# A change to a kernel

A Trainium2 kernel in raw Bass. Each change is traced through the code before it is run; then its result is given, and at the end why.

## The inputs

From the reference program:

~~~python
kernel_name = 'mk_lm_tower_d1_tok_ids256_r4_a9478b'
~~~

The reference program's inputs, by name, type and shape:

~~~text
x: int32 [128, 128]
L0_tok_emb_table: float32 [25001, 64]
L0_tok_geo_table: float32 [25001, 64]
L0_tok_visit_table: float32 [25001, 24]
L0_tok_w_item: float32 [64, 64]
L0_tok_b_item: float32 [64]
L0_tok_w_geo: float32 [64, 64]
L0_tok_b_geo: float32 [64]
L0_tok_w_visit: float32 [24, 64]
L0_tok_b_visit: float32 [64]
L0_tok_w_fuse: float32 [192, 64]
L0_tok_b_fuse: float32 [64]
L0_tok_ln_gamma: float32 [64]
L0_tok_ln_beta: float32 [64]
L0_attn_Wq: float32 [64, 64]
L0_attn_bq: float32 [64]
L0_attn_Wk: float32 [64, 64]
L0_attn_bk: float32 [64]
L0_attn_Wv: float32 [64, 64]
L0_attn_bv: float32 [64]
L0_attn_Wo: float32 [64, 64]
L0_attn_bo: float32 [64]
L0_ffn_attention_mask: float32 [8, 1, 1, 1024]
L0_ffn_wr: float32 [64, 1]
L0_ffn_br: float32 [1]
L0_ffn_w1: float32 [64, 256]
L0_ffn_b1: float32 [256]
L0_ffn_w2: float32 [256, 64]
L0_ffn_b2: float32 [64]
~~~

## The kernel

This version passes the check below. Parts that the changes do not touch are left out, as marked.

~~~python
from contextlib import ExitStack
import concourse.bass as bass
from concourse import mybir
F32 = mybir.dt.float32
F32R = mybir.dt.float32r
BF16 = mybir.dt.bfloat16
I32 = mybir.dt.int32
ALU = mybir.AluOpType
ACT = mybir.ActivationFunctionType
AX = mybir.AxisListType.X
P = 128
D = 64
VD = 24
FEAT = 2 * D + VD
HEADS = 4
HD = D // HEADS
VC = 32
HID = 4 * D
GB = 4
NG = P // GB
GT = GB * P
ROW = P // HEADS
KEEP = P // 2 - 1
LN_EPS = 1e-5
SCALE = HD ** -0.5
LOWEST = -3.0e38
FIRST = 4
TAIL = P - GB * 4
PARTS = ((0, TAIL), (TAIL, P))
DVE_SUMS = ((0, 16), (16, 8), (24, 8), (32, 8), (40, 8), (48, 8), (TAIL, 8), (P - GB, GB))
POOL_SUMS = ((56, 8), (64, 8), (72, 8), (80, 8), (88, 8), (96, 8), (104, 8), (TAIL + 8, 4))
ACT_SCALES = (1, 2, 3)
STORES = "PPPDDPPPPDDDDPDD"
_COLS = [
# ... lines 35 to 44 left out
PACKED = _at
def build(nc, ids, table, packed, out):
    with ExitStack() as ctx:
        def sb(name, shape, dt=F32):
            return ctx.enter_context(nc.sbuf_tensor(name, shape, dt))
        def sem(name):
            return ctx.enter_context(nc.semaphore(name))
        wt = sb("wt", [P, PACKED])
        w = {n: wt[:, a:b] for n, (a, b) in COL.items()}
        wo_part = sb("wo_part", [P, 3, D], BF16)
        wo_rest = sb("wo_rest", [P, 2, D])
        ident = w["ident"]
        ident_bf = sb("ident_bf", [P, P], BF16)
        ones = sb("ones", [P, P])
        g_tenth = sb("g_tenth", [P, D])
        b_tenth = sb("b_tenth", [P, D])
        ids_sb = sb("ids_sb", [P, P], I32)
        idx_all = sb("idx_all", [P, P], I32)
        valid = sb("valid", [P, P])
        R = sb("R", [P, P, D])
        Y = sb("Y", [P, P, D])
        W = sb("W", [P, P])
        idx = [sb(f"idx{p}", [P, GB], I32) for p in range(2)]
        G = [sb(f"G{p}", [P, GB, FEAT]) for p in range(2)]
        gv = sb("gv", [P, GB, VD])
        ig_in = sb("ig_in", [P, GT])
        vi_in = sb("vi_in", [P, P])
        cat = sb("cat", [P, GT])
        catv = sb("catv", [P, 2 * P])
        fused = sb("fused", [P, 2 * P])
        st1, st2, st3 = (sb(f"st{n}", [P, GB, 6]) for n in (1, 2, 3))
        mv1, mv2, mv3 = (sb(f"mv{n}", [P, GB, 2]) for n in (1, 2, 3))
        ve1, ve2, ve3 = (sb(f"ve{n}", [P, GB]) for n in (1, 2, 3))
        rs1, rs2, rs3 = (sb(f"rs{n}", [P, GB]) for n in (1, 2, 3))
        rm1 = sb("rm1", [P, GB])
        minus_half = sb("minus_half", [P, GB])
        c1 = sb("c1", [P, GB, D])
        t1 = sb("t1", [P, GB, D])
        s1 = sb("s1", [P, GB, D])
        u = sb("u", [P, GB, D])
        u0 = sb("u0", [P, GB, D])
        c2 = sb("c2", [P, GB, D])
        x2 = sb("x2", [P, GB, D])
        x2t = sb("x2t", [P, 2 * P])
        q_s = [sb(f"q_s{p}", [P, GT]) for p in range(2)]
        k_s = [sb(f"k_s{p}", [P, GT]) for p in range(2)]
        V = [sb(f"V{p}", [P, GB, HEADS, VC]) for p in range(2)]
        neg_max = sb("neg_max", [P, P])
        max_t = sb("max_t", [GB * HEADS, P])
        prob = sb("prob", [P, GB, HEADS, P])
        pv_t = sb("pv_t", [P, GT])
        rsum = sb("rsum", [P, GB, HEADS])
        o = sb("o", [P, GB, P], BF16)
        o_t = sb("o_t", [P, GT], BF16)
        c3 = sb("c3", [P, GB, D])
        x3 = sb("x3", [P, GB, D])
        x3t = sb("x3t", [P, 2 * P])
        xw = sb("xw", [P, GB, D])
        hid = sb("hid", [P, 2, GT])
        table_for = sb("table_for", [1, 2])
        wt_rank = sb("wt_rank", [P, P])
        left = sb("left", [P, P])
        top = sb("top", [P, 8])
        over = sb("over", [P, P])
        equal = sb("equal", [P, P])
        order = sb("order", [P, P])
        room = sb("room", [P, 1])
        coef_t = sb("coef_t", [P, P])
        coef = sb("coef", [P, P])
        psum = ctx.enter_context(nc.psum_tensor("psum", [P, 8, 512], F32))
        bank = [psum[:, n, :] for n in range(8)]
        ids_in = sem("ids_in")
        consts_in = sem("consts_in")
        consts_ready = sem("consts_ready")
        zeros_ready = sem("zeros_ready")
        ids_ready = sem("ids_ready")
        gathered = [sem(f"gathered{p}") for p in range(2)]
        S = {n: sem(n) for n in (
            "idx_ready", "gv_ready", "gt_ready", "vt_ready", "gt_out", "vt_out", "ig_ready",
            "vi_ready",
            "cat_ready", "catv_ready", "fu_ready", "fused_ready", "ft_ready",
            "st1_ready", "mv1_ready", "ve1_ready", "rs1_ready", "rm1_ready", "c1_ready", "t1_ready", "s1_ready", "c2_ready", "c3_ready",
            "u0_ready", "u_ready", "h1_ready", "st2_ready", "mv2_ready",
            "ve2_ready", "rs2_ready", "x2_ready",
            "xt_ready", "x2t_ready", "q_ready", "k_ready", "v_ready",
# ... lines 130 to 135 left out
        )}
        wT_ready, vector_step, coefT_ready, cT_ready, coef_ready = (
            sem(n) for n in ("wT_ready", "vector_step", "coefT_ready", "cT_ready", "coef_ready"))
        scaled, summed, pool_scaled, pool_summed = (
            sem(n) for n in ("scaled", "summed", "pool_scaled", "pool_summed"))
        act_scaled = sem("act_scaled")
        stored = sem("stored")
        passed = sem("passed")
        def wait(eng, name, per, g, k=None, alone=False):
            k = per if k is None else k
            if type(g) is int:
                if g < 0:
                    return
                if g >= NG:
                    g, k = NG - 1, per
            eng.wait_ge(S[name], g * per + k)
            if alone and type(g) is not int:
                eng.sem_inc(passed, 1)
        def ends(eng, name, per, g, k=None, alone=False):
            if type(g) is int:
                wait(eng, name, per, g, k, alone)
        def on(g):
            return type(g) is not int or 0 <= g < NG
        def of(tile, g):
            return tile[:, bass.ds(g * GB, GB)]
        def pipeline(eng, step, ahead=2):
            turns = (NG - ahead - FIRST) // 2
            for i in range(-2, FIRST):
                step(i, i % 2, i // 2)
            with eng.Fori(0, turns) as t:
                for odd in range(2):
                    step(t * 2 + (FIRST + odd), odd, t + FIRST // 2)
            for i in range(FIRST + 2 * turns, NG - 2):
                step(i, i % 2, i // 2)
        def late(i):
            return type(i) is int and i >= NG
        def ffn_bank(d):
            return 1 if late(d + 1) else 6
        Q_BANKS, K_BANKS = (3, 4), (1, 2)
        def two_banks(banks, part=0):
            first, last = banks
            return psum[:, first:last + 1, part * 2 * P:(part + 1) * 2 * P]
        def by_row(tile):
            return tile.rearrange("p (r n) -> p r n", r=2)
        def slot(s):
            at = s % 2 * 2 + s // 2
            return slice(at * P, (at + 1) * P), at
        def wo_bank(e):
            return bank[3] if late(e + 1) else bank[6]
        block = ctx.enter_context(nc.Block())
        @block.sync
        def _(sp):
            sp.dma_start(ids_sb[:, :], ids).then_inc(ids_in, 16)
            sp.dma_start(wt[:, :], packed).then_inc(consts_in, 16)
            sp.wait_ge(zeros_ready, 3)
            def step(i, odd, half):
                c = i
                if on(c):
                    wait(sp, "max_t_ready", 1, c)
                    sp.dma_start(q_s[odd][HD:P:ROW, :].rearrange("h (b q) -> h b q", b=GB),
                                 max_t[:, :]).then_inc(S["max_row_in"], 16)
            pipeline(sp, step)
            step(NG - 2, 0, NG // 2 - 1)
            step(NG - 1, 1, NG // 2 - 1)
            def store(first, count):
                sp.dma_start(out[first:first + count, :, :].rearrange("b t d -> t b d"),
                             R[:, first:first + count, :]).then_inc(stored, 16)
            n_dve = n_pool = 0
            for who in STORES:
                if who == "D":
                    sp.wait_ge(summed, n_dve + 1)
                    store(*DVE_SUMS[n_dve])
                    n_dve += 1
                else:
                    sp.wait_ge(pool_summed, n_pool + 1)
                    store(*POOL_SUMS[n_pool])
                    n_pool += 1
            sp.wait_ge(stored, 16 * len(STORES))
        @block.gpsimd
        def _(pool):
            def fetch(g, par):
                wait(pool, "idx_ready", 1, g, alone=True)
                wait(pool, "gt_ready", 1, g - 2, alone=True)
                wait(pool, "gv_ready", 1, g - 2, alone=True)
                wait(pool, "u_ready", 1, g - 2, alone=True)
                for b in range(GB):
                    pool.indirect_dma_start(
                        G[par][:, b, :], None, table,
                        bass.IndirectOffsetOnAxis(ap=idx[par][:, b:b + 1], axis=0),
                    ).then_inc(gathered[par], 16)
            def rstd(ve, rs, src, dst, g):
                wait(pool, src, 1, g, alone=True)
                pool.tensor_tensor(rs[:, :], ve[:, :], minus_half[:, :], ALU.pow
                                   ).then_inc(S[dst], 1)
            def base(g, par):
                wait(pool, "h1_ready", 1, g - 1, alone=True)
                pool.tensor_tensor(
                    u0[:, :, :], of(valid, g).unsqueeze(2).to_broadcast([P, GB, D]),
                    b_tenth[:, :].unsqueeze(1).to_broadcast([P, GB, D]), ALU.mult
                ).then_inc(S["u0_ready"], 1)
                wait(pool, "u0_ready", 1, g, alone=True)
                pool.tensor_tensor(u[:, :, :], u0[:, :, :], G[par][:, :, 0:D], ALU.add
                                   ).then_inc(S["u_ready"], 1)
            def visit(g, par, g_half):
                pool.wait_ge(gathered[par], g_half * 64 + 64)
                wait(pool, "vt_ready", 1, g - 1, alone=True)
                pool.tensor_copy(gv[:, :, :], G[par][:, :, 2 * D:FEAT]).then_inc(S["gv_ready"], 1)
            pool.wait_ge(ids_ready, 2)
            fetch(0, 0)
            pool.memset(minus_half[:, :], -0.5)
            pool.memset(neg_max[:, :], 0.0)
            pool.memset(o[:, :, :], 0.0).then_inc(zeros_ready, 1)
            pool.wait_ge(zeros_ready, 1)
            pool.memset(o[:, :, D:D + 1], 1.0).then_inc(zeros_ready, 1)
            for p in range(2):
                pool.memset(V[p][:, :, :, HD + 1:VC], 0.0)
                last = pool.memset(V[p][:, :, :, HD:HD + 1], 1.0)
            last.then_inc(zeros_ready, 1)
            visit(0, 0, 0)
            pool.wait_ge(consts_ready, 1)
            base(0, 0)
            def add_routed(n):
                first, count = POOL_SUMS[n]
                part = slice(first, first + count)
                pool.tensor_tensor(Y[:, part, :], Y[:, part, :],
                                   coef[:, part].unsqueeze(2).to_broadcast([P, count, D]),
                                   ALU.mult).then_inc(pool_scaled, 1)
                pool.wait_ge(pool_scaled, n + 1)
                pool.tensor_tensor(R[:, part, :], R[:, part, :], Y[:, part, :], ALU.add
                                   ).then_inc(pool_summed, 1)
            def weighted(d):
                wait(pool, "x3_ready", 1, d, alone=True)
                wait(pool, "w_ready", 1, d - 1, alone=True)
                pool.tensor_tensor(xw[:, :, :], x3[:, :, :],
                                   w["wr"].unsqueeze(1).to_broadcast([P, GB, D]), ALU.mult
                                   ).then_inc(S["xw_ready"], 1)
            def add_x3(d):
                wait(pool, "x3_ready", 1, d, alone=True)
                pool.tensor_tensor(of(R, d), of(R, d), x3[:, :, :], ALU.add
                                   ).then_inc(S["r_ready"], 1)
            def step(i, odd, half):
                a, d, nxt = i + 2, i - 2, i + 3
                if on(d):
                    rstd(ve3, rs3, "ve3_ready", "rs3_ready", d)
                if on(nxt):
                    fetch(nxt, 1 - odd)
                if on(a):
                    rstd(ve1, rs1, "ve1_ready", "rs1_ready", a)
                if on(nxt):
                    visit(nxt, 1 - odd, half + 1 + odd)
                if on(d):
                    weighted(d)
                if on(d):
                    add_x3(d)
                if on(nxt):
                    base(nxt, 1 - odd)
                if on(a):
                    rstd(ve2, rs2, "ve2_ready", "rs2_ready", a)
            pipeline(pool, step, ahead=3)
            rstd(ve3, rs3, "ve3_ready", "rs3_ready", NG - 4)
            weighted(NG - 4)
            add_x3(NG - 4)
            rstd(ve3, rs3, "ve3_ready", "rs3_ready", NG - 3)
            weighted(NG - 3)
            add_x3(NG - 3)
            pool.wait_ge(coef_ready, 1)
            wait(pool, "y_ready", 1, TAIL // GB - 1)
            add_routed(0)
            rstd(ve3, rs3, "ve3_ready", "rs3_ready", NG - 2)
            weighted(NG - 2)
            add_x3(NG - 2)
            add_routed(1)
            add_routed(2)
            rstd(ve3, rs3, "ve3_ready", "rs3_ready", NG - 1)
            weighted(NG - 1)
            add_x3(NG - 1)
            add_routed(3)
            add_routed(4)
            add_routed(5)
            add_routed(6)
            pool.wait_ge(coef_ready, 2)
            wait(pool, "y_ready", 1, NG - 2)
            add_routed(7)
        @block.scalar
        def _(act):
            def scale_routed(n):
                act.wait_ge(coef_ready, 1)
                wait(act, "y_ready", 1, TAIL // GB - 1)
                first, count = DVE_SUMS[n]
                for q in range(first, first + count):
                    last = act.activation(Y[:, q, :], Y[:, q, :], ACT.Copy, scale=coef[:, q:q + 1])
                last.then_inc(act_scaled, 1)
            act.wait_ge(consts_ready, 1)
            act.wait_ge(zeros_ready, 3)
            def exponentials(c, h):
                ends(act, "pv_ready", 1, c - 1)
                wait(act, "st_ready", HEADS, c, h + 1)
                act.activation(prob[:, :, h, :], bank[h].rearrange("p (b q) -> p b q", b=GB),
                               ACT.Exp, scale=SCALE).then_inc(S["prob_ready"], 1)
            def hidden(d, m):
                ends(act, "f2_ready", 1, d - 1)
                wait(act, "f1_ready", 4, d)
                act.activation(by_row(hid[:, m, :]), two_banks((ffn_bank(d), ffn_bank(d) + 1), m),
                               ACT.Gelu_apprx_tanh, bias=w["b_1"][:, m:m + 1]
                               ).then_inc(S["hid_ready"], 1)
            def gathered_out(a):
                wait(act, "gt_ready", 1, a)
                act.activation(ig_in[:, :], bank[4][:, :], ACT.Copy).then_inc(S["gt_out"], 1)
            def visits_out(a):
                wait(act, "vt_ready", 1, a)
                act.activation(vi_in[0:GB * VD, :], bank[5][0:GB * VD, 0:P], ACT.Copy
                               ).then_inc(S["vt_out"], 1)
            def item_geo(a):
                wait(act, "ig_ready", 1, a)
                act.activation(cat[:, :], bank[6][:, :], ACT.Gelu, bias=w["b_ig"]
                               ).then_inc(S["cat_ready"], 1)
            def visit(a):
                wait(act, "vi_ready", 1, a)
                act.activation(catv[:, :], bank[7][:, 0:2 * P], ACT.Gelu, bias=w["b_vi"]
                               ).then_inc(S["catv_ready"], 1)
            def values_out(e):
                wait(act, "pv_ready", 1, e)
                act.activation(pv_t[:, :], bank[5][:, :], ACT.Copy
                               ).then_inc(S["pvt_out"], 1)
            def x2_out(b):
                wait(act, "xt_ready", 1, b)
                ends(act, "v_ready", 1, b - 1)
                act.activation(x2t[:, :], bank[4][:, 0:2 * P], ACT.Copy).then_inc(S["x2t_ready"], 1)
            def fuse(a):
                wait(act, "fu_ready", 1, a)
                ends(act, "ft_ready", 1, a - 1)
                act.activation(fused[:, :], bank[6][:, 0:2 * P], ACT.Gelu, bias=w["b_fu"]
                               ).then_inc(S["fused_ready"], 1)
            def maxima_out(c):
                wait(act, "mt_ready", 1, c)
                ends(act, "max_row_in", 16, c - 1)
                act.activation(max_t[:, :], bank[0][0:GB * HEADS, 0:P], ACT.Copy
                               ).then_inc(S["max_t_ready"], 1)
            def x3_out(d):
                wait(act, "x3t_ready", 1, d)
                act.activation(x3t[:, :], bank[ffn_bank(d) + 1][:, 0:2 * P], ACT.Copy
                               ).then_inc(S["x3t_out"], 1)
            def load_for_ffn():
                act.activation(table_for[0:1, 0:1], ident[0:1, 0:1], ACT.Gelu_apprx_tanh)
            def queries_out(b, odd):
                wait(act, "q_ready", 2, b)
                ends(act, "st_ready", HEADS, b - 2)
                act.activation(by_row(q_s[1 - odd][:, :]), two_banks(Q_BANKS),
                               ACT.Identity, bias=w["b_q"]).then_inc(S["qs_ready"], 1)
            def load_for_exp():
                act.activation(table_for[0:1, 1:2], ident[0:1, 0:1], ACT.Exp)
            def step(i, odd, half):
                a, b, c, e, d = i + 2, i + 1, i, i - 1, i - 2
                if on(e):
                    exponentials(e, 2)
                if on(e):
                    exponentials(e, 3)
                if on(e):
                    exponentials(e, 0)
                if on(e):
                    exponentials(e, 1)
                if on(a):
                    gathered_out(a)
                if on(a):
                    visits_out(a)
                if on(a):
                    item_geo(a)
                if on(a):
                    visit(a)
                if on(e):
                    values_out(e)
                if on(b):
                    x2_out(b)
                if on(a):
                    fuse(a)
                if on(c):
                    maxima_out(c)
                if on(d):
                    x3_out(d)
                if on(d):
                    load_for_ffn()
                if on(b):
                    queries_out(b, odd)
                if on(d):
                    hidden(d, 0)
                if on(d):
                    hidden(d, 1)
            pipeline(act, step)
            exponentials(NG - 3, 2)
            exponentials(NG - 3, 3)
            exponentials(NG - 3, 0)
            exponentials(NG - 3, 1)
            values_out(NG - 3)
            x2_out(NG - 1)
            maxima_out(NG - 2)
            x3_out(NG - 4)
            load_for_ffn()
            queries_out(NG - 1, 0)
            hidden(NG - 4, 0)
            hidden(NG - 4, 1)
            exponentials(NG - 2, 2)
            exponentials(NG - 2, 3)
            exponentials(NG - 2, 0)
            exponentials(NG - 2, 1)
            x3_out(NG - 3)
            values_out(NG - 2)
            load_for_ffn()
            maxima_out(NG - 1)
            hidden(NG - 3, 0)
            hidden(NG - 3, 1)
            load_for_exp()
            exponentials(NG - 1, 0)
            exponentials(NG - 1, 1)
            exponentials(NG - 1, 2)
            exponentials(NG - 1, 3)
            values_out(NG - 1)
            x3_out(NG - 2)
            load_for_ffn()
            hidden(NG - 2, 0)
            hidden(NG - 2, 1)
            scale_routed(1)
            x3_out(NG - 1)
            scale_routed(2)
            hidden(NG - 1, 0)
            hidden(NG - 1, 1)
            scale_routed(3)
        @block.vector
        def _(dve):
            dve.wait_ge(ids_in, 16)
            dve.tensor_scalar(idx_all[:, :], ids_sb[:, :], 0, 25000, ALU.max, ALU.min
                              ).then_inc(ids_ready, 1)
            dve.tensor_scalar(valid[:, :], ids_sb[:, :], 0, None, ALU.not_equal
                              ).then_inc(ids_ready, 1)
            dve.wait_ge(ids_ready, 2)
            dve.tensor_copy(idx[0][:, :], of(idx_all, 0)).then_inc(S["idx_ready"], 1)
            dve.memset(ones[:, :], 1.0)
            dve.wait_ge(consts_in, 16)
            dve.tensor_copy(wo_part[:, 0, :], w["w_o"])
            dve.tensor_copy(ident_bf[:, :], ident)
            dve.tensor_scalar(g_tenth[:, :], w["gamma"], 0.1, None, ALU.mult)
            dve.tensor_scalar(b_tenth[:, :], w["beta"], 0.1, None, ALU.mult
                              ).then_inc(vector_step, 1)
            dve.wait_ge(vector_step, 1)
            dve.tensor_tensor(wo_rest[:, 0, :], w["w_o"], wo_part[:, 0, :], ALU.subtract
                              ).then_inc(vector_step, 1)
            dve.wait_ge(vector_step, 2)
            dve.tensor_copy(wo_part[:, 1, :], wo_rest[:, 0, :]).then_inc(vector_step, 1)
            dve.wait_ge(vector_step, 3)
            dve.tensor_tensor(wo_rest[:, 1, :], wo_rest[:, 0, :], wo_part[:, 1, :], ALU.subtract
                              ).then_inc(vector_step, 1)
            dve.wait_ge(vector_step, 4)
            dve.tensor_copy(wo_part[:, 2, :], wo_rest[:, 1, :]).then_inc(consts_ready, 1)
            setup_steps = 4
            dve.wait_ge(consts_ready, 1)
            dve.wait_ge(zeros_ready, 3)
            def stats(src, st, done, g):
                for b in range(GB):
                    last = dve.bn_stats(st[:, b, :], src(b))
                last.then_inc(S[done], 1)
            def means(st, mv, st_done, mv_done, g):
                wait(dve, st_done, 1, g, alone=True)
                for b in range(GB):
                    last = dve.bn_aggr(mv[:, b, :], st[:, b, :])
                last.then_inc(S[mv_done], 1)
            def variances(mv, ve, mv_done, ve_done, g):
                wait(dve, mv_done, 1, g)
                dve.tensor_scalar(ve[:, :], mv[:, :, 1], LN_EPS, None, ALU.add
                                  ).then_inc(S[ve_done], 1)
            def over_features(column):
                return column.unsqueeze(2).to_broadcast([P, GB, D])
            def center(dst, src, mv, done, g):
                wait(dve, "mv" + done[1:], 1, g)
                dve.tensor_tensor(dst[:, :, :], src, over_features(mv[:, :, 0]), ALU.subtract
                                  ).then_inc(S[done], 1)
            def scale(dst, src, rs, done):
                dve.tensor_tensor(dst[:, :, :], src[:, :, :], over_features(rs[:, :]), ALU.mult
                                  ).then_inc(S[done], 1)
            def kept(g):
                return lambda s: R[:, bass.ds(g * GB + s, 1), :].rearrange("p b d -> p (b d)")
            ft = bank[5][:, 0:GB * D].rearrange("p (b d) -> p b d", b=GB)
            n = [setup_steps]
            def done(ins):
                n[0] += 1
                ins.then_inc(vector_step, 1)
                dve.wait_ge(vector_step, n[0])
            def take_weights(part):
                rows = slice(0, PARTS[part][1] - PARTS[part][0])
                dve.wait_ge(wT_ready, part + 1)
                done(dve.tensor_scalar(wt_rank[rows, :], bank[4 * (1 - part)][rows, 0:P],
                                       w["br"][rows, :], None, ALU.add))
            def rounds(part, r0, r1):
                rows = slice(0, PARTS[part][1] - PARTS[part][0])
                for r in range(r0, r1):
                    src = left if r else wt_rank
                    done(dve.max(top[rows, :], src[rows, :]))
                    done(dve.match_replace(left[rows, :], top[rows, :], src[rows, :], LOWEST))
            def select(part):
# ... lines 533 to 536 left out
                done(dve.tensor_scalar(equal[rows, :], wt_rank[rows, :], least, None,
                                       ALU.is_equal))
                dve.tensor_reduce(room[rows, :], over[rows, :], AX, ALU.add, negate=True)
                done(dve.tensor_tensor_scan(order[rows, :], ones[rows, :],
                                            equal[rows, :], 0.0, ALU.mult, ALU.add))
                done(dve.tensor_scalar(room[rows, :], room[rows, :], float(KEEP), None, ALU.add))
                done(dve.scalar_tensor_tensor(order[rows, :], order[rows, :], room[rows, :],
                                              equal[rows, :], ALU.is_le, ALU.mult))
                done(dve.tensor_tensor(order[rows, :], order[rows, :], over[rows, :], ALU.add))
                dve.tensor_tensor(coef_t[rows, :], order[rows, :], wt_rank[rows, :], ALU.mult
                                  ).then_inc(coefT_ready, 1)
            def take_coef(part):
                dve.wait_ge(cT_ready, part + 1)
                first, end = PARTS[part]
                dve.tensor_copy(coef[:, first:end], bank[4][:, 0:end - first]
                                ).then_inc(coef_ready, 1)
                dve.wait_ge(coef_ready, part + 1)
            def add_routed(n):
                first, count = DVE_SUMS[n]
                part = slice(first, first + count)
                if n in ACT_SCALES:
                    dve.wait_ge(act_scaled, ACT_SCALES.index(n) + 1)
                else:
                    dve.tensor_tensor(Y[:, part, :], Y[:, part, :],
                                      coef[:, part].unsqueeze(2).to_broadcast([P, count, D]),
                                      ALU.mult).then_inc(scaled, 1)
                    dve.wait_ge(scaled, n + 1 - sum(m < n for m in ACT_SCALES))
                dve.tensor_tensor(R[:, part, :], R[:, part, :], Y[:, part, :], ALU.add
                                  ).then_inc(summed, 1)
            def ffn_out(d):
                wait(dve, "f2_ready", 1, d)
                dve.tensor_tensor(
                    of(Y, d), bank[ffn_bank(d) + 1][:, 0:GB * D].rearrange("p (b d) -> p b d", b=GB),
                    w["b2"].unsqueeze(1).to_broadcast([P, GB, D]), ALU.add
                ).then_inc(S["y_ready"], 1)
            def residual(d):
                wait(dve, "wo_ready", 1, d)
                dve.tensor_tensor(of(R, d), of(R, d),
                                  wo_bank(d)[:, 0:GB * D].rearrange("p (b d) -> p b d", b=GB),
                                  ALU.add).then_inc(S["h2_ready"], 1)
            def maxima(c, heads):
                for h in heads:
                    wait(dve, "s_ready", HEADS, c, h + 1)
                    dve.tensor_reduce(neg_max[:, GB * h:GB * h + GB],
                                      bank[h].rearrange("p (b k) -> p b k", b=GB),
                                      AX, ALU.max, negate=True).then_inc(S["max_ready"], 1)
            pv = bank[5][:, :].rearrange("p (b h d) -> p b h d", b=GB, h=HEADS)
            def next_indices(n, odd):
                dve.tensor_copy(idx[1 - odd][:, :], of(idx_all, n)
                                ).then_inc(S["idx_ready"], 1)
            def norm2(b):
                wait(dve, "rs2_ready", 1, b)
                ends(dve, "xt_ready", 1, b - 1)
                wait(dve, "c2_ready", 1, b)
                scale(x2, c2, rs2, "x2_ready")
            def norm3(d):
                wait(dve, "rs3_ready", 1, d)
                ends(dve, "r_ready", 1, d - 1)
                ends(dve, "x3t_ready", 1, d - 1)
                wait(dve, "c3_ready", 1, d)
                scale(x3, c3, rs3, "x3_ready")
            def sums(e):
                wait(dve, "pb_ready", 1, e)
                dve.reciprocal(rsum[:, :, :], pv[:, :, :, HD]).then_inc(S["rsum_ready"], 1)
            def divide(e):
                wait(dve, "rsum_ready", 1, e)
                ends(dve, "ot_ready", 1, e - 1)
                dve.tensor_tensor(
                    o[:, :, 0:D].rearrange("p b (h d) -> p b h d", h=HEADS), pv[:, :, :, 0:HD],
                    rsum[:, :, :].unsqueeze(3).to_broadcast([P, GB, HEADS, HD]), ALU.mult
                ).then_inc(S["o_ready"], 1)
            def keys_out(b, odd):
                wait(dve, "k_ready", 2, b)
                ends(dve, "st_ready", HEADS, b - 2)
                dve.tensor_scalar(by_row(k_s[1 - odd][:, :]), two_banks(K_BANKS), w["b_k"],
                                  None, ALU.add).then_inc(S["ks_ready"], 1)
            def attention_out(e):
                wait(dve, "ot_ready", 1, e)
                dve.tensor_copy(o_t[:, :], bank[0][:, 0:2 * P].bitcast(BF16)
                                ).then_inc(S["o_t_ready"], 1)
            def with_gamma(a):
                wait(dve, "c1_ready", 1, a)
                dve.tensor_tensor(t1[:, :, :], c1[:, :, :],
                                  g_tenth[:, :].unsqueeze(1).to_broadcast([P, GB, D]), ALU.mult
                                  ).then_inc(S["t1_ready"], 1)
            def v_out(b, odd):
                wait(dve, "v_ready", 1, b)
                ends(dve, "pv_ready", 1, b - 2)
                dve.tensor_tensor(
                    V[1 - odd][:, :, :, 0:HD],
                    bank[4][:, 0:GB * D].rearrange("p (b h d) -> p b h d", b=GB, h=HEADS),
                    w["bv"].rearrange("p (h d) -> p h d", h=HEADS).unsqueeze(1).to_broadcast(
                        [P, GB, HEADS, HD]), ALU.add).then_inc(S["v_out"], 1)
            def masked(a):
                wait(dve, "t1_ready", 1, a, alone=True)
                ends(dve, "u_ready", 1, a)
                wait(dve, "rs1_ready", 1, a, alone=True)
                dve.tensor_tensor(rm1[:, :], rs1[:, :], of(valid, a), ALU.mult
                                  ).then_inc(S["rm1_ready"], 1)
            def norm1(a):
                wait(dve, "rm1_ready", 1, a, alone=True)
                scale(s1, t1, rm1, "s1_ready")
            def rows(a):
                wait(dve, "s1_ready", 1, a)
                dve.tensor_tensor(of(R, a), s1[:, :, :], u[:, :, :], ALU.add
                                  ).then_inc(S["h1_ready"], 1)
            def sums3(e):
                wait(dve, "h2_ready", 1, e, alone=True)
                stats(kept(e), st3, "st3_ready", e)
            def route(d):
                wait(dve, "xw_ready", 1, d)
                dve.tensor_reduce(of(W, d), xw[:, :, :], AX, ALU.add
                                  ).then_inc(S["w_ready"], 1)
            def step(i, odd, half):
                a, b, c, e, d = i + 2, i + 1, i, i - 1, i - 2
                if on(i + 3):
                    next_indices(i + 3, odd)
                if on(d):
                    center(c3, of(R, d), mv3, "c3_ready", d)
                if on(b):
                    norm2(b)
                if on(d):
                    norm3(d)
                if on(c):
                    maxima(c, (1,))
                if on(e):
                    sums(e)
                if on(e):
                    divide(e)
                if on(b):
                    keys_out(b, odd)
                if on(e):
                    attention_out(e)
                if on(a):
                    wait(dve, "ft_ready", 1, a, alone=True)
                    stats(lambda s: ft[:, s, :], st1, "st1_ready", a)
                if on(a):
                    means(st1, mv1, "st1_ready", "mv1_ready", a)
                if on(a):
                    variances(mv1, ve1, "mv1_ready", "ve1_ready", a)
                if on(a):
                    center(c1, ft, mv1, "c1_ready", a)
                if on(a):
                    with_gamma(a)
                if on(b):
                    v_out(b, odd)
                if on(a):
                    masked(a)
                if on(a):
                    norm1(a)
                if on(e):
                    residual(e)
                if on(a):
                    rows(a)
                if on(e):
                    sums3(e)
                if on(a):
                    wait(dve, "h1_ready", 1, a, alone=True)
                    stats(kept(a), st2, "st2_ready", a)
                if on(e):
                    means(st3, mv3, "st3_ready", "mv3_ready", e)
                if on(a):
                    means(st2, mv2, "st2_ready", "mv2_ready", a)
                if on(d):
                    ffn_out(d)
                if on(a):
                    variances(mv2, ve2, "mv2_ready", "ve2_ready", a)
                if on(e):
                    variances(mv3, ve3, "mv3_ready", "ve3_ready", e)
                if on(b):
                    maxima(b, (0,))
                if on(b):
                    maxima(b, (2,))
                if on(a):
                    center(c2, of(R, a), mv2, "c2_ready", a)
                if on(b):
                    maxima(b, (3,))
                if on(d):
                    route(d)
            pipeline(dve, step, ahead=3)
            take_weights(0)
            center(c3, of(R, NG - 4), mv3, "c3_ready", NG - 4)
            norm2(NG - 1)
            norm3(NG - 4)
            maxima(NG - 2, (1,))
            sums(NG - 3)
            divide(NG - 3)
            keys_out(NG - 1, 0)
            attention_out(NG - 3)
            rounds(0, 0, 4)
            v_out(NG - 1, 0)
            residual(NG - 3)
            sums3(NG - 3)
            means(st3, mv3, "st3_ready", "mv3_ready", NG - 3)
            ffn_out(NG - 4)
            variances(mv3, ve3, "mv3_ready", "ve3_ready", NG - 3)
            center(c3, of(R, NG - 3), mv3, "c3_ready", NG - 3)
            route(NG - 4)
            rounds(0, 4, 6)
            norm3(NG - 3)
            maxima(NG - 1, (0, 1, 2, 3))
            sums(NG - 2)
            divide(NG - 2)
            attention_out(NG - 2)
            rounds(0, 6, KEEP // 8)
            select(0)
            residual(NG - 2)
            sums3(NG - 2)
            means(st3, mv3, "st3_ready", "mv3_ready", NG - 2)
            variances(mv3, ve3, "mv3_ready", "ve3_ready", NG - 2)
            center(c3, of(R, NG - 2), mv3, "c3_ready", NG - 2)
            ffn_out(NG - 3)
            route(NG - 3)
            take_coef(0)
            norm3(NG - 2)
            sums(NG - 1)
# ... lines 753 to 758 left out
            variances(mv3, ve3, "mv3_ready", "ve3_ready", NG - 1)
            center(c3, of(R, NG - 1), mv3, "c3_ready", NG - 1)
            wait(dve, "r_ready", 1, TAIL // GB - 1)
            add_routed(0)
# ... lines 763 to 780 left out
        def _(pe):
            pe.wait_ge(consts_ready, 1)
            pe.wait_ge(zeros_ready, 3)
            mm = nc.tensor.matmul
            def attention_t(e):
                wait(pe, "o_ready", 1, e)
                wait(pe, "max_t_ready", 1, e + 1)
                for s in range(GB):
                    last = mm(bank[0][:, s * D:(s + 1) * D].bitcast(BF16),
                              o[:, s, :], ident_bf[:, :], start=True, stop=True,
                              is_transpose=True)
                last.then_inc(S["ot_ready"], 1)
# ... lines 793 to 804 left out
            def ffn_second(d):
                wait(pe, "hid_ready", 2, d)
                for s in range(GB):
                    for m in range(2):
                        last = mm(bank[ffn_bank(d) + 1][:, s * D:(s + 1) * D],
                                  hid[:, m, slot(s)[0]], w["w_2"][:, m * D:(m + 1) * D],
                                  start=(m == 0), stop=(m == 1))
                last.then_inc(S["f2_ready"], 1)
            def weights_t(part):
                first, end = PARTS[part]
                wait(pe, "w_ready", 1, end // GB - 1)
                wait(pe, "v_out", 1, NG - 2 + part)
                mm(bank[4 * (1 - part)][0:end - first, 0:P], W[:, first:end], ident,
                   start=True, stop=True, is_transpose=True).then_inc(wT_ready, 1)
            def coefficients(part):
                rows = slice(0, PARTS[part][1] - PARTS[part][0])
                pe.wait_ge(coefT_ready, part + 1)
                mm(bank[4][:, rows], coef_t[rows, :], ident[rows, rows],
                   start=True, stop=True, is_transpose=True).then_inc(cT_ready, 1)
            def values(odd):
                for s in range(GB):
                    for h in range(HEADS):
                        last = mm(bank[5][h * VC:(h + 1) * VC, s * P:(s + 1) * P],
                                  V[1 - odd][:, s, h, :], prob[:, slot(s)[1], h, :],
                                  start=True, stop=True, tile_position=(0, h * VC))
                last.then_inc(S["pv_ready"], 1)
            def values_back(e):
                wait(pe, "pvt_out", 1, e)
                for s in range(GB):
                    last = mm(bank[5][:, s * P:(s + 1) * P], pv_t[:, s * P:(s + 1) * P], ident,
                              start=True, stop=True, is_transpose=True)
                last.then_inc(S["pb_ready"], 1)
            def scores_t(odd, at):
                tok = slice(at * P, (at + 1) * P)
                for h in range(HEADS):
                    rows = slice(ROW * h, ROW * h + ROW)
                    last = mm(bank[h][:, tok], k_s[odd][rows, tok], q_s[odd][rows, tok],
                              start=True, stop=True, tile_position=(ROW * h, 0))
                    if at == GB - 1:
                        last.then_inc(S["st_ready"], 1)
            def gathered_t(a, odd, half):
                pe.wait_ge(gathered[odd], (half + 1) * 64 + 64)
                wait(pe, "v_out", 1, a - 2)
                for s in range(GB):
                    last = mm(bank[4][:, s * P:(s + 1) * P], G[odd][:, s, 0:2 * D], ident,
                              start=True, stop=True, is_transpose=True)
                last.then_inc(S["gt_ready"], 1)
            def visits_t(a):
                wait(pe, "gv_ready", 1, a)
                wait(pe, "c1_ready", 1, a - 1)
                mm(bank[5][0:GB * VD, 0:P], gv[:, :, :].rearrange("p b d -> p (b d)"), ident,
                   start=True, stop=True, is_transpose=True).then_inc(S["vt_ready"], 1)
            def scores(c, odd):
                wait(pe, "ks_ready", 1, c)
# ... lines 859 to 868 left out
            def item_geo(a):
                wait(pe, "gt_out", 1, a)
                wait(pe, "h2_ready", 1, a - 4)
                mm(bank[6][:, :], w["w_ig"], ig_in[:, :], start=True, stop=True
                   ).then_inc(S["ig_ready"], 1)
            def visit(a):
                wait(pe, "vt_out", 1, a)
                wait(pe, "y_ready", 1, a - 5)
                for n in range(2):
                    last = mm(bank[7][:, n * P:(n + 1) * P],
                              w["w_vi"][0:GB * VD, n * P:(n + 1) * P], vi_in[0:GB * VD, :],
                              start=True, stop=True)
                last.then_inc(S["vi_ready"], 1)
            def values_of(e, odd):
                ends(pe, "prob_ready", GB, e)
                ends(pe, "v_out", 1, e)
                wait(pe, "vt_out", 1, e + 3)
                values(odd)
# ... lines 887 to 895 left out
            def x2_t(b):
                wait(pe, "x2_ready", 1, b)
                ends(pe, "gt_out", 1, b + 1)
                for j in range(2):
                    last = mm(bank[4][:, j * P:(j + 1) * P],
                              x2[:, 2 * j:2 * j + 2, :].rearrange("p r d -> p (r d)"),
                              ident, start=True, stop=True, is_transpose=True)
                last.then_inc(S["xt_ready"], 1)
# ... lines 904 to 911 left out
            def maxima_t(c):
                wait(pe, "max_ready", GB, c)
                mm(bank[0][:, 0:P], neg_max[:, :], ident, start=True, stop=True,
                   is_transpose=True).then_inc(S["mt_ready"], 1)
            def queries(b):
# ... lines 917 to 923 left out
            def keys(b):
                ends(pe, "max_ready", GB, b - 1)
                for r in range(2):
                    rows = slice(r * D, r * D + D)
                    mm(bank[K_BANKS[r]][:, 0:2 * P], w["w_k"][rows, :], x2t[rows, :],
                       start=True, stop=True, tile_position=(r * D, 0)
                       ).then_inc(S["k_ready"], 1)
            def fused_t(a):
                wait(pe, "fused_ready", 1, a)
                wait(pe, "o_ready", 1, a - 3)
                for n in range(2):
                    last = mm(bank[5][:, n * P:(n + 1) * P], fused[:, n * P:(n + 1) * P],
                              ident, start=True, stop=True, is_transpose=True)
                last.then_inc(S["ft_ready"], 1)
# ... lines 938 to 947 left out
            def scores_back(c, odd):
                wait(pe, "max_row_in", 16, c)
                wait(pe, "o_t_ready", 1, c - 1)
                wait(pe, "qs_ready", 1, c + 1)
                wait(pe, "ks_ready", 1, c + 1)
                for at in range(GB):
                    scores_t(odd, at)
            def v_product(b):
                wait(pe, "qs_ready", 1, b)
                for j in range(2):
                    last = mm(bank[4][:, j * P:(j + 1) * P], x2t[:, j * P:(j + 1) * P],
                              w["w_v"], start=True, stop=True)
                last.then_inc(S["v_ready"], 1)
            def step(i, odd, half):
                a, b, c, e, d = i + 2, i + 1, i, i - 1, i - 2
                if on(a):
                    gathered_t(a, odd, half)
                if on(a):
                    visits_t(a)
                if on(c):
                    scores(c, odd)
                if on(a):
                    item_geo(a)
                if on(a):
                    visit(a)
                if on(e):
                    values_of(e, odd)
                if on(a):
                    fuse(a)
                if on(b):
                    x2_t(b)
                if on(e):
                    values_back(e)
                if on(d):
                    x3_t(d)
                if on(c):
                    maxima_t(c)
                if on(b):
                    queries(b)
                if on(b):
                    keys(b)
                if on(e):
                    attention_t(e)
                if on(a):
                    fused_t(a)
                if on(d):
                    ffn_first(d)
                if on(c):
                    scores_back(c, odd)
                if on(b):
                    v_product(b)
                if on(e):
                    project(e)
                if on(d):
                    ffn_second(d)
            pipeline(pe, step)
            scores(NG - 2, 0)
            weights_t(0)
# ... lines 1006 to 1041 left out
def kernel(x, L0_tok_emb_table, L0_tok_geo_table, L0_tok_visit_table, L0_tok_w_item,
# ... lines 1043 to 1051 left out
    def per_head(wt):
        wide = np.zeros((wt.shape[0], HEADS, ROW), np.float32)
        wide[:, :, :HD] = wt.reshape(wt.shape[0], HEADS, HD)
        return wide.reshape(wt.shape[0], P)
    for n, src in (("w_q", L0_attn_Wq), ("w_k", L0_attn_Wk)):
        c[n][:D] = c[n][D:] = per_head(np.asarray(src).T)
# ... lines 1058 to 1078 left out
    c["b_1"][:, 0], c["b_1"][:, 1] = np.asarray(L0_ffn_b1)[:P], np.asarray(L0_ffn_b1)[P:]
    c["b_k"][HD::ROW] = 1.0
    arrays = {
        "ids": np.ascontiguousarray(np.asarray(x).T),
# ... lines 1083 to 1087 left out
    args = [nc.dram_tensor(n, a.shape, mybir.dt.from_np(a.dtype), kind="ExternalInput").ap()
            for n, a in arrays.items()]
    out = nc.dram_tensor("out", (P, P, D), F32, kind="ExternalOutput").ap()
    build(nc, *args, out)
    r = run_bass_kernel_spmd(nc, [arrays], core_ids=[0])
    return r.results[0]["out"]
~~~

## The check

Each version is built for the chip and then run in the instruction-level simulator with its race detector on. The run must end, and the outputs must be finite and agree with the reference within bounds. A version can fail by a data race, a semaphore race, a deadlock, NaN or inf, wrong values, a read of memory that it has not written, or a refusal by the build. The simulator fills memory that was never written with NaN and refuses most reads of bytes that still belong to an earlier tile.

## Change 1, to the kernel above

~~~diff
--- before.py
+++ after.py
@@ -81,8 +81,8 @@
         c1 = sb("c1", [P, GB, D])
         t1 = sb("t1", [P, GB, D])
         s1 = sb("s1", [P, GB, D])
-        u = sb("u", [P, GB, D])
-        u0 = sb("u0", [P, GB, D])
+        u = [sb(f"u{p}", [P, GB, D]) for p in range(2)]
+        u_base = sb("u_base", [P, GB, D])
         c2 = sb("c2", [P, GB, D])
         x2 = sb("x2", [P, GB, D])
         x2t = sb("x2t", [P, 2 * P])
@@ -169,6 +169,8 @@
                 step(i, i % 2, i // 2)
         def late(i):
             return type(i) is int and i >= NG
+        def filling(i):
+            return type(i) is int and i < 0
         def ffn_bank(d):
             return 1 if late(d + 1) else 6
         Q_BANKS, K_BANKS = (3, 4), (1, 2)
@@ -228,13 +230,14 @@
                 pool.tensor_tensor(rs[:, :], ve[:, :], minus_half[:, :], ALU.pow
                                    ).then_inc(S[dst], 1)
             def base(g, par):
-                wait(pool, "h1_ready", 1, g - 1, alone=True)
+                wait(pool, "h1_ready", 1, g - 2, alone=True)
+                wait(pool, "u_ready", 1, g - 1, alone=True)
                 pool.tensor_tensor(
-                    u0[:, :, :], of(valid, g).unsqueeze(2).to_broadcast([P, GB, D]),
+                    u_base[:, :, :], of(valid, g).unsqueeze(2).to_broadcast([P, GB, D]),
                     b_tenth[:, :].unsqueeze(1).to_broadcast([P, GB, D]), ALU.mult
                 ).then_inc(S["u0_ready"], 1)
                 wait(pool, "u0_ready", 1, g, alone=True)
-                pool.tensor_tensor(u[:, :, :], u0[:, :, :], G[par][:, :, 0:D], ALU.add
+                pool.tensor_tensor(u[par][:, :, :], u_base[:, :, :], G[par][:, :, 0:D], ALU.add
                                    ).then_inc(S["u_ready"], 1)
             def visit(g, par, g_half):
                 pool.wait_ge(gathered[par], g_half * 64 + 64)
@@ -242,18 +245,12 @@
                 pool.tensor_copy(gv[:, :, :], G[par][:, :, 2 * D:FEAT]).then_inc(S["gv_ready"], 1)
             pool.wait_ge(ids_ready, 2)
             fetch(0, 0)
-            pool.memset(minus_half[:, :], -0.5)
-            pool.memset(neg_max[:, :], 0.0)
-            pool.memset(o[:, :, :], 0.0).then_inc(zeros_ready, 1)
-            pool.wait_ge(zeros_ready, 1)
-            pool.memset(o[:, :, D:D + 1], 1.0).then_inc(zeros_ready, 1)
-            for p in range(2):
-                pool.memset(V[p][:, :, :, HD + 1:VC], 0.0)
-                last = pool.memset(V[p][:, :, :, HD:HD + 1], 1.0)
-            last.then_inc(zeros_ready, 1)
-            visit(0, 0, 0)
+            fetch(1, 1)
             pool.wait_ge(consts_ready, 1)
+            pool.wait_ge(zeros_ready, 3)
+            pool.wait_ge(gathered[0], 64)
             base(0, 0)
+            fetch(2, 0)
             def add_routed(n):
                 first, count = POOL_SUMS[n]
                 part = slice(first, first + count)
@@ -274,24 +271,28 @@
                 pool.tensor_tensor(of(R, d), of(R, d), x3[:, :, :], ALU.add
                                    ).then_inc(S["r_ready"], 1)
             def step(i, odd, half):
-                a, d, nxt = i + 2, i - 2, i + 3
+                a, d, nxt, far = i + 2, i - 2, i + 3, i + 4
                 if on(d):
                     rstd(ve3, rs3, "ve3_ready", "rs3_ready", d)
-                if on(nxt):
-                    fetch(nxt, 1 - odd)
+                if on(d):
+                    weighted(d)
+                if on(d):
+                    add_x3(d)
+                if on(nxt) and not (filling(i) and i == -2):
+                    visit(nxt, 1 - odd, half + 1 + odd)
+                if on(nxt) and not filling(i):
+                    base(nxt, 1 - odd)
                 if on(a):
                     rstd(ve1, rs1, "ve1_ready", "rs1_ready", a)
-                if on(nxt):
-                    visit(nxt, 1 - odd, half + 1 + odd)
-                if on(d):
-                    weighted(d)
-                if on(d):
-                    add_x3(d)
-                if on(nxt):
+                if on(far) and not filling(i):
+                    fetch(far, odd)
+                if on(nxt) and filling(i):
                     base(nxt, 1 - odd)
                 if on(a):
                     rstd(ve2, rs2, "ve2_ready", "rs2_ready", a)
-            pipeline(pool, step, ahead=3)
+                if type(i) is int and i == -2:
+                    fetch(3, 1)
+            pipeline(pool, step, ahead=4)
             rstd(ve3, rs3, "ve3_ready", "rs3_ready", NG - 4)
             weighted(NG - 4)
             add_x3(NG - 4)
@@ -461,13 +462,23 @@
             scale_routed(3)
         @block.vector
         def _(dve):
+            dve.memset(minus_half[:, :], -0.5)
+            dve.memset(neg_max[:, :], 0.0)
+            dve.memset(o[:, :, :], 0.0).then_inc(zeros_ready, 1)
+            dve.wait_ge(zeros_ready, 1)
+            dve.memset(o[:, :, D:D + 1], 1.0).then_inc(zeros_ready, 1)
+            for p in range(2):
+                dve.memset(V[p][:, :, :, HD + 1:VC], 0.0)
+                last = dve.memset(V[p][:, :, :, HD:HD + 1], 1.0)
+            last.then_inc(zeros_ready, 1)
             dve.wait_ge(ids_in, 16)
             dve.tensor_scalar(idx_all[:, :], ids_sb[:, :], 0, 25000, ALU.max, ALU.min
                               ).then_inc(ids_ready, 1)
             dve.tensor_scalar(valid[:, :], ids_sb[:, :], 0, None, ALU.not_equal
                               ).then_inc(ids_ready, 1)
             dve.wait_ge(ids_ready, 2)
-            dve.tensor_copy(idx[0][:, :], of(idx_all, 0)).then_inc(S["idx_ready"], 1)
+            for p in range(2):
+                dve.tensor_copy(idx[p][:, :], of(idx_all, p)).then_inc(S["idx_ready"], 1)
             dve.memset(ones[:, :], 1.0)
             dve.wait_ge(consts_in, 16)
             dve.tensor_copy(wo_part[:, 0, :], w["w_o"])
@@ -486,6 +497,10 @@
             dve.wait_ge(vector_step, 4)
             dve.tensor_copy(wo_part[:, 2, :], wo_rest[:, 1, :]).then_inc(consts_ready, 1)
             setup_steps = 4
+            for p in range(2):
+                dve.wait_ge(gathered[p], 64)
+                wait(dve, "vt_ready", 1, p - 1)
+                dve.tensor_copy(gv[:, :, :], G[p][:, 0:GB, 2 * D:FEAT]).then_inc(S["gv_ready"], 1)
             dve.wait_ge(consts_ready, 1)
             dve.wait_ge(zeros_ready, 3)
             def stats(src, st, done, g):
@@ -636,9 +651,9 @@
             def norm1(a):
                 wait(dve, "rm1_ready", 1, a, alone=True)
                 scale(s1, t1, rm1, "s1_ready")
-            def rows(a):
+            def rows(a, odd):
                 wait(dve, "s1_ready", 1, a)
-                dve.tensor_tensor(of(R, a), s1[:, :, :], u[:, :, :], ALU.add
+                dve.tensor_tensor(of(R, a), s1[:, :, :], u[odd][:, :, :], ALU.add
                                   ).then_inc(S["h1_ready"], 1)
             def sums3(e):
                 wait(dve, "h2_ready", 1, e, alone=True)
@@ -649,8 +664,10 @@
                                   ).then_inc(S["w_ready"], 1)
             def step(i, odd, half):
                 a, b, c, e, d = i + 2, i + 1, i, i - 1, i - 2
-                if on(i + 3):
-                    next_indices(i + 3, odd)
+                if on(i + 4):
+                    if filling(i):
+                        dve.wait_ge(gathered[odd], 64)
+                    next_indices(i + 4, 1 - odd)
                 if on(d):
                     center(c3, of(R, d), mv3, "c3_ready", d)
                 if on(b):
@@ -687,7 +704,7 @@
                 if on(e):
                     residual(e)
                 if on(a):
-                    rows(a)
+                    rows(a, odd)
                 if on(e):
                     sums3(e)
                 if on(a):
@@ -713,7 +730,7 @@
                     maxima(b, (3,))
                 if on(d):
                     route(d)
-            pipeline(dve, step, ahead=3)
+            pipeline(dve, step, ahead=4)
             take_weights(0)
             center(c3, of(R, NG - 4), mv3, "c3_ready", NG - 4)
             norm2(NG - 1)
~~~

### Trace

1. The hunks in order.
- Buffers: `u` becomes two tiles `u0`/`u1` of `[P, GB, D]`; the old `u0` becomes `u_base`.
- A helper `filling(i)` is true for static negative i.
- `base` waits `h1_ready` of g-2 and `u_ready` of g-1, and writes `u[par]`.
- Pool prologue: memsets and `visit(0, 0, 0)` go; `fetch(1, 1)`, waits on `zeros_ready` 3 and `gathered[0]` 64, and `fetch(2, 0)` come.
- Pool step: `weighted`/`add_x3` move up, `visit` precedes the `ve1` rstd and, outside the filling steps, so does `base`, `fetch` handles i+4, and `fetch(3, 1)` closes step -2. `ahead=4`.
- Vector prologue: the memsets, both `idx` tiles, and `gv` copies for groups 0 and 1.
- Vector step: `rows(a, odd)` reads `u[odd]`; indices are written for i+4; `ahead=4`.

2. Names and space. Tensor names `u0` and `u1` come from the list, and the former `u0` is now `u_base`, so no name is declared twice in the printed lines. Growth is 4*64*4 = 1024 bytes per partition. The large tiles R and Y take 64 KiB of roughly 208 KiB, so no near-limit sum arises. The moved memsets target SBUF, which the vector engine may write, as is the case for the `gv` copy out of `G[p]`.

3. Loop bounds. With `ahead=4`, turns = (32-4-4)//2 = 12, so the dynamic loop runs i = 4..27 and the static rest is i = 28, 29. At i = 27, far = 31 and nxt = 30. At i = 28, far = 32 is off and nxt = 31 is on; at i = 29 both are off. Every group 0..31 is fetched once: 0, 1, 2, then 3 in step -2, then 4..31 from steps 0..27. `visit`: 0 and 1 on vector, 2 from step -1, through 31 at i = 28. `base`: 0 in the prologue, 1 at step -2, through 31. The index writes are 0, 1, then 2..31. Counts agree.

4. Parity. far = i+4 shares i's parity, so `fetch(far, odd)` fills `G[odd]`. `next_indices(i + 4, 1 - odd)` writes `idx[1-(1-odd)]` = `idx[odd]`. Group i+2 has parity odd, so `rows` reads the tile `base` wrote one step earlier as `u[1-odd]`. `visit(2)` runs at i = -1 (odd 1, half -1): count 1*64+64 = 128 on `gathered[0]`, right for its second fetch. `visit(3)` at i = 0 waits 128 on `gathered[1]`, also right.

5. Removed memsets: who orders the readers? `minus_half` is written first on the vector queue; pool's `wait_ge(zeros_ready, 3)` precedes every rstd. The third increment hangs on a later vector instruction, and the Trainium skill page on PSUM states that the VectorE queue is strict FIFO. The ones column of `o` is written after `dve.wait_ge(zeros_ready, 1)`. PE, ACT and SP still wait for 3. All three increments now come from one engine, with nothing else adding to that semaphore.

6. Could the start hang? Pool issues fetches 0 and 1 once `idx_ready` reaches 1 and 2, both before the vector engine waits on constants. Vector then raises `consts_ready`, waits `gathered[0]` 64, copies `gv`, waits `gathered[1]` 64 and `vt_ready` 1. PE has `consts_ready` and `zeros_ready`, runs `gathered_t(0)` and `visits_t(0)` (`gv_ready` 1, no `c1_ready` wait for -1), giving `vt_ready` 1. The second `gv` copy proceeds. Pool's `fetch(2, 0)` needs `idx_ready` 3 from vector step -2, `gt_ready` 1, `gv_ready` 1 and `u_ready` 1, none of which depends on a later pool instruction.

7. Does `base(1, 1)` read `G[1]` before its gather lands? Pool has no own wait for `gathered[1]` at 64. Before it, pool runs the rstd for group 0, which waits `ve1_ready` 1. Vector raises that in step -2, after its prologue `dve.wait_ge(gathered[p], 64)` with p = 1. The chain gather -> vector wait -> `ve1_ready` -> pool is complete, provided pool's rstd wait precedes `base(1)`, and the step prints them in that order.

8. Rest of the fill. Step -2: rstd2(0), then `fetch(3, 1)` waits `idx_ready` 4 (vector step -1's first act, only needing `gathered[1]` 64), `gt_ready` 2 (PE step -1), `gv_ready` 2, `u_ready` 2. PE step -1 reaches `gathered_t(1)` without pool. Vector `norm2(0)` needs rs2(0), already issued. Step -1 pool: `visit(2)` waits `vt_ready` 2; `visits_t(1)` needs `gv_ready` 2 and `c1_ready` 1. Its increment, the third of `gv_ready`, follows vector's second through `vt_ready`, so no mixed-source ambiguity. rstd1(1), then `base(2, 0)` waits `h1_ready` 1, done in vector step -2.

9. Are the shared `gathered` semaphores ambiguous? Four transfers of 16 make each 64. `fetch(2, 0)` is issued after `idx_ready` 3, which follows both vector waits on `gathered[0]`, and after `gt_ready` 1, which follows PE's wait. `fetch(3, 1)` is likewise after `idx_ready` 4 and `gt_ready` 2. Later, `fetch(i+4)` follows pool's own `visit(i+2)` and PE's `gt_ready(i+2)`. Only full counts are used, as the Trainium skill's DMA page requires for landed data.

10. Overwriting `idx[odd]` at vector step i: is the gather of i+2 finished reading? No direct wait exists once i >= 0. In step i-1, `masked(i+1)` waits `rs1_ready(i+1)`. Pool step i-1 runs `visit(i+2)` with its `gathered` wait before that rstd. For i = 0 this is `visit(2)` before rstd1(1); for i = 1, `visit(3)` before rstd1(2); for i = 10, `visit(12)` before rstd1(11). The moved order of pool's calls is what protects the index tile. For i = -2 and -1 the added `gathered[odd]` waits cover it.

11. The u tiles. `base(g)` overwrites group g-2's tile; `h1_ready` of g-2 follows `rows(g-2)`. `u_base` is reused after `u_ready` of g-1. In the dynamic loop `ends(dve, "u_ready", ...)` emits nothing, so `rows(a)` relies on `rs1_ready(a)`: `base(a)` ran in pool step i-1 and precedes rstd1(a) in step i on the same queue, with u work ahead of it in FIFO. Group 2's `base` follows rstd1(1) but precedes rstd1(2), so it holds.

12. `G` and `gv` reuse. `fetch(i+4)` waits `gt_ready`, `gv_ready`, `u_ready` of i+2, the three readers' completions. The vector-written `gv` for 0 and 1 counts in `gv_ready`. `visit(g)` waits `vt_ready` of g-1.

13. Does the moved `weighted`/`add_x3` leave x3 unsafe? In the loop `norm3(d)` drops its `r_ready` wait, but the preceding `norm2(i+1)` waits `rs2_ready(i+1)`, issued at the end of pool step i-1, after `add_x3(d-1)`. rs1, rs2, rs3 and their ve tiles are each overwritten only after a wait for an increment that the opposite engine makes with or after its read of the old value.

14. Cyclic waits at a middle step, i = 10. Pool: rstd3(8) uses vector step 9; `weighted(8)` needs x3(8), early in vector step 10, which needs rs2(11) from pool step 9. `visit(13)` needs `vt_ready(12)`: PE step 10's `gathered_t(12)` and `visits_t(12)` need v_out(10), c1(11), gv(12), all of step 9. `base(13)` needs h1(11), step 9. Then rstd1(12) releases vector's `masked(12)`. The fetch of 14 needs `idx_ready` 15, written first in vector step 10. No cycle appears; `project`, `queries`, `scores`, `x3_t`, `fuse` and `ffn_first` are partly or wholly unprinted and unchanged.

15. Weighing. No fault was found. The riskiest access is the index overwrite for i+4, closed by `wait(dve, "rs1_ready", 1, a, alone=True)` with pool's `visit` ahead of the `ve1` rstd. Next is `base(1, 1)` reading `G[1]`, closed through `ve1_ready`. The forecast is that the version passes.

Verdict before the run: it passes the check (chance of passing: 88 in 100).

### Result

The version passed the check. It also gave the right result on a Trainium2 chip.

## Why change 1 passed

A near version failed with a data race:

~~~text
RaceCondition: Single-core race (core 0)
WRITE(idx0) without proper synchronization with prior op READ(idx0) that updates gathered0 to 16, but this WRITE only waited on gathered0 >= 0.
Prior Instruction I-123 :  PL DMACopy out=[dt.float32@G0_set:[[608, 128], [1, 152]]] in=[dt.float32@table_set:[[152, 25001], [1, 152]], dt.int32@idx0_set:[[4, 128], [1, 1]], R[Pool_last_index_121]] queue=qPoolDynamic mode=Copy oob_is_err=True cce_op=AluOpType.bypass single_packet=False ant_dge_precooked=False  update:S[gathered0]+=16
[cut]
~~~

From that version to this one (the hunks that bear on the fault; 4 others are left out):

~~~diff
--- before.py
+++ after.py
@@ -493,4 +498,8 @@
             dve.tensor_copy(wo_part[:, 2, :], wo_rest[:, 1, :]).then_inc(consts_ready, 1)
             setup_steps = 4
+            for p in range(2):
+                dve.wait_ge(gathered[p], 64)
+                wait(dve, "vt_ready", 1, p - 1)
+                dve.tensor_copy(gv[:, :, :], G[p][:, 0:GB, 2 * D:FEAT]).then_inc(S["gv_ready"], 1)
             dve.wait_ge(consts_ready, 1)
             dve.wait_ge(zeros_ready, 3)
@@ -657,4 +666,6 @@
                 a, b, c, e, d = i + 2, i + 1, i, i - 1, i - 2
                 if on(i + 4):
+                    if filling(i):
+                        dve.wait_ge(gathered[odd], 64)
                     next_indices(i + 4, 1 - odd)
                 if on(d):
~~~

The easiest place to break is the index tile. Vector step -2 runs `next_indices(i + 4, 1 - odd)` with i = -2. It writes group 2 into `idx[0]`, the tile that the gathers of `fetch(0, 0)` read. The message names this kind of pair: READ(idx0) by a Pool DMACopy that raises `gathered0` to 16, and a WRITE(idx0) that had waited only for `gathered0 >= 0`. The message does not print the writer; it is likely this step -2 copy.

In the near version the vector queue had no wait on `gathered` before that write. This version has two. The `gv` prologue has `dve.wait_ge(gathered[p], 64)`, and the step has `dve.wait_ge(gathered[odd], 64)` under `filling(i)`. Each gather adds 16 and there are four, so 64 means that every reader of the tile has finished. The same pair of waits covers `idx[1]` at step -1.

From i = 0 on, the order is indirect. Pool runs `visit(i+2)`, with its own `gathered` wait, before the rstd for group i+1. The vector engine waits for that `rs1_ready` in step i-1, before it overwrites the tile.

The rule comes from the message: a write over bytes that a DMA reads must be ordered after that read, here by waiting for that DMA's semaphore, directly or, as in the steady loop here, through a chain of waits. The Trainium skill's DMA page adds that only the full count proves completion.

The trace in hindsight. The forecast was right. Step 10 decided it, with step 9 for the counts.

Step 8 is false in "only needing `gathered[1]` 64": the fourth `idx_ready` increment also stands behind all of vector step -2, which waits among others for `ft_ready` 1, `u_ready` 1 and `rs1_ready` 1. PE raises `ft_ready` with no need of `fetch(3, 1)`, and pool raises the other two before it, so no cycle follows.

Step 11 closed the loop's `u` read by queue order. A direct wait was missed: `base(i+3)` waits for `u_ready` of i+2 before rstd1(i+2).

Step 14 leaned on left-out lines being unchanged. The result settles the doubts about a deadlock in the fill and about races in the checker; the chip run shows a right result there.

To carry over. When an index tile is refilled further ahead of an indirect gather, check in the prologue and the first static steps, apart from the steady loop, that the engine rewriting the tile has a chain to the full gather count of its last reader.
